# A change to a kernel

A Trainium2 kernel in raw Bass. Each change is traced through the code before it is run; then its result is given, and at the end why.

## The inputs

The reference program's inputs, by name, type and shape:

~~~text
L0_attn_x: float32 [4, 512, 128]
L0_attn_ln_g: float32 [128]
L0_attn_ln_b: float32 [128]
L0_attn_mh_g: float32 [8, 64]
L0_attn_mh_b: float32 [8, 64]
L0_attn_W_up_l: float32 [256, 128]
L0_attn_b_up_l: float32 [256]
L0_attn_W_up_r: float32 [512, 128]
L0_attn_b_up_r: float32 [512]
L0_attn_W_down: float32 [128, 512]
L0_attn_b_down: float32 [128]
L0_attn_conv_w: float32 [4]
L0_attn_conv_b: float32 []
L0_attn_W_skip: float32 [512, 256]
L0_attn_b_skip: float32 [512]
L0_attn_W_i: float32 [8, 256]
L0_attn_b_i: float32 [8]
L0_attn_W_f: float32 [8, 256]
L0_attn_b_f: float32 [8]
L0_attn_W_o: float32 [512, 256]
L0_attn_b_o: float32 [512]
L0_attn_W_q: float32 [512, 256]
L0_attn_b_q: float32 [512]
L0_attn_W_k: float32 [512, 256]
L0_attn_b_k: float32 [512]
L0_attn_W_v: float32 [512, 256]
L0_attn_b_v: float32 [512]
L0_ffn_w_router: float32 [128, 8]
L0_ffn_w1: float32 [8, 128, 512]
L0_ffn_b1: float32 [8, 512]
L0_ffn_w2: float32 [8, 512, 128]
L0_ffn_b2: float32 [8, 128]
~~~

## The kernel

This version passes the check below. Parts that the changes do not touch are left out, as marked.

~~~python
import math
from contextlib import ExitStack
import concourse.bass as bass
from concourse import mybir
F32 = mybir.dt.float32
F32R = mybir.dt.float32r
BF16 = mybir.dt.bfloat16
I32 = mybir.dt.int32
U32 = mybir.dt.uint32
ALU = mybir.AluOpType
ACT = mybir.ActivationFunctionType
AX_X = mybir.AxisListType.X
P = 128
# ... lines 14 to 16 left out
NC = 4
S = NC * P
# ... lines 19 to 27 left out
H = 8
HD = 64
HID = H * HD
NP_ = H // 2
# ... lines 32 to 36 left out
FROWS = 4
# ... lines 38 to 66 left out
        self.before = self.base + self.n
# ... lines 68 to 71 left out
def macaron(nc, x, consts, colpack, rowpack, w_router, w1, w2, b2, wul, wult, wurt, wqt, wkt, wskt, wvt, wot,
# ... lines 73 to 75 left out
    slots = [nc.dram_tensor(f"slots_{f}", [n * P, w], F32, kind="Internal").ap()
             for f, (n, w) in enumerate(((NBLK, SLOT), (NFILL * FROWS, SLOT1)))]
    by_token = nc.dram_tensor("by_token", [NT * P + NBLK * P, D], F32, kind="Internal").ap()
    with ExitStack() as ctx:
# ... lines 80 to 83 left out
        bank = [ctx.enter_context(nc.psum_tensor(f"bank{i}", [P, 512], F32)) for i in range(8)]
        with ExitStack() as first:
            def whole(name, shape):
                return first.enter_context(nc.sbuf_tensor(name, shape, F32))
# ... lines 88 to 118 left out
        WOT = sb("WOT", [P, 2, HID])
# ... lines 120 to 167 left out
        QKT = sb("QKT", [P, 8, 512])
        QT, KT = QKT[:, 0:4, :], QKT[:, 4:8, :]
        FILL = QKT[:, :, :].rearrange("p a n -> p (a n)")[:, 0:NBLK * SLOT].rearrange("p (k w) -> p k w", w=SLOT)
        YG = QT.rearrange("p a (t d) -> p (a t) d", d=D)
# ... lines 172 to 198 left out
        E1 = sb("E1", [P, NP_, P])
        QS = sb("QS", [P, NP_, P])
        KW = sb("KW", [P, 2, H, HD])
        VX = sb("VX", [P, 2, H, HD + 1])
# ... lines 203 to 213 left out
        PT = WOT[:, :, :].rearrange("p i (m t) -> p i m t", t=P)
# ... lines 215 to 217 left out
        CS = sb("CS", [P, NP_, HD + 1])
# ... lines 219 to 233 left out
        dve_step, pool_step = sem("dve_step"), sem("pool_step")
# ... lines 235 to 262 left out
        dm_full, dm_free, st_full, pt_ready = sem("dm_full"), sem("dm_free"), sem("st_full"), sem("pt_ready")
        hv_full, hv_read, cs_ready, qs_ready = sem("hv_full"), sem("hv_read"), sem("cs_ready"), sem("qs_ready")
# ... lines 265 to 269 left out
        NB_ = bank[6:8]
# ... lines 271 to 286 left out
        DM_USES = ["carry", "columns", *(f"{what}{c}" for c in range(NC) for what in ("even", "odd", "state"))]
# ... lines 288 to 290 left out
        def dm_read_at(b, use):
            return dm_free, b * NDM + DM_USES.index(use) + 2
# ... lines 293 to 314 left out
        def _(sp):
# ... lines 316 to 330 left out
            for f in range(2):
                if f == 1:
                    for i in range(NFILL):
                        rows = slots[1][i * FROWS * P:(i + 1) * FROWS * P, :]
                        rows = rows.rearrange("(p k) w -> p k w", p=P)
                        for at in (0, SLOT):
                            sp.dma_start(rows[:, :, at:at + SLOT], FILL1[:, :, :]).then_inc(slots_filled[1], 16)
# ... lines 338 to 366 left out
                    load_block(j, j, first[j])
                with sp.Fori(0, TAIL // RING - 1) as n:
                    for j in range(RING):
                        turn(RING * n + j, j, n)
                for k in range(TAIL - RING, NBLK):
                    turn(k, k % RING, k // RING)
                for j in range(RING):
                    sp.wait_ge(y_sent[f][j], 16 * len(range(j, NBLK, RING)))
                if f == 0:
                    for q in range(4):
                        sp.dma_start(YG[:, 4 * q:4 * q + 4, :], by_token[512 * q:512 * (q + 1), :]
                                     .rearrange("(t p) d -> p t d", p=P)).then_inc(y_loaded[q], 16)
        @block.gpsimd
        def _(pool):
            g = nc.gpsimd
            step = Steps(pool, pool_step)
            step.did(g.memset(MHALF[:, :], -0.5))
            def count(at, pattern, base, per_partition):
                n = math.prod(num for _, num in pattern)
                return g.iota(IO[:, at:at + n], pattern, base=base, channel_multiplier=per_partition,
                              allow_small_or_imprecise_dtypes=True)
            step.did(count(0, [[0, 1]], 0, 1))
            step.did(count(1, [[-Q, 3]], -Q, 1))
            step.did(count(4, [[8, 3]], 8, 0))
            step.did(count(8, [[2, 4]], 0, 0))
            step.did(count(16, [[0, 4], [1, Q]], 0, 0))
            step.settle()
            count(144, [[1, NC], [0, H]], 0, 0).then_inc(counted, 1)
            step.did(g.memset(FILL, 0.0))
            step.did(g.memset(FILL1[:, :, 0:D], 0.0))
            step.did(g.memset(FILL1[:, :, D:SLOT], 1.0e6))
            step.settle()
            def rstd(f, group):
                lo, hi = GROUPS[f][group]
                pool.wait_ge(var_ready[f], group + 1)
                g.tensor_tensor(LNA[:, 5, lo:hi], LNA[:, 4, lo:hi], MHALF[:, lo:hi], ALU.pow).then_inc(rstd_ready[f], 1)
            def token_numbers(f):
                step.do(g.tensor_copy(XN[f][:, :, D], const("token")))
            def scatter(f, lo, hi, done):
                for t in range(lo, hi):
                    g.indirect_dma_start(out=slots[f], out_offset=bass.IndirectOffsetOnAxis(ap=POS[:, t:t + 1], axis=0),
                                         in_=XN[f][:, t, :], in_offset=None).then_inc(done, 16)
            def ffn(f):
                if f == 0:
                    pool.wait_ge(first_loaded, 32)
                    g.tensor_copy(FILL[:, :, D], const("fill")).then_inc(fill_made, 1)
                    rstd(0, 0)
                    rstd(0, 1)
                    g.memset(ZB[:, :, :], 1.0)
                    g.memset(VX[:, :, :, :], 1.0).then_inc(cleared, 1)
                    token_numbers(0)
                    pool.wait_ge(slots_filled[0], 16)
                    pool.wait_ge(pos_ready[0], 1)
                    pool.wait_ge(xn_ready[0], NT)
                    scatter(0, 0, NT, scattered[0])
                else:
                    pool.wait_ge(pos_ready[1], 2)
                    pool.wait_ge(share_ready, 2)
                    pool.wait_ge(x_copied[1], 16)
                    pool.wait_ge(*tr_read_at(NB - 1, "d3"))
                    pool.wait_ge(xn_ready[1], NT)
                    scatter(1, EARLY, NT, scattered[1])
                for k in range(NBLK):
                    j = k % RING
                    pool.wait_ge(y_ready[f], k + 1)
                    number = bass.IndirectOffsetOnAxis(ap=IDX[:, j:j + 1], axis=0)
                    if f == 0:
                        ins = g.indirect_dma_start(out=by_token, out_offset=number, in_=YB[:, j, :], in_offset=None)
                    else:
                        ins = g.indirect_dma_start(out=out, out_offset=number, in_=YB[:, j, :], in_offset=None,
                                                   bounds_check=NT * P - 1, oob_is_err=False)
                    ins.then_inc(y_sent[f][j], 16)
            def norms(b):
                pool.wait_ge(a_var, 2 * b + 1)
                g.tensor_tensor(LA[:, 7, :], LA[:, 5, :], MHALF[:, 0:4], ALU.pow).then_inc(a_rstd, 1)
                pool.wait_ge(a_var, 2 * b + 2)
                g.tensor_tensor(LA[:, 6, :], LA[:, 4, :], MHALF[:, 0:4], ALU.pow).then_inc(a_rstd, 1)
# ... lines 444 to 460 stand in the diff
                pool.wait_ge(slots_filled[1], 32 * NFILL)
                pool.wait_ge(x_copied[0], 16)
                pool.wait_ge(pos_ready[1], 1)
                pool.wait_ge(share_ready, 1)
                pool.wait_ge(xn_ready[1], EARLY)
                scatter(1, 0, AMID, scattered_early)
                roots(b, 3)
                scatter(1, AMID, EARLY, scattered_early)
                rstd(1, 1)
            ffn(0)
            pool.wait_ge(cols_loaded, 48)
            norms(0)
            with pool.Fori(0, NB - 1) as b:
                sequence(b, False)
            sequence(NB - 1, True)
            ffn(1)
        @block.scalar
        def _(act):
            a = nc.scalar
            act.dma_start(K[:, 0:FIRST], consts[:, 0:FIRST]).then_inc(first_loaded, 16)
            act.dma_start(WR[:, :], w_router).then_inc(first_loaded, 16)
            def xn_channels(f, q):
                if f == 0:
                    act.wait_ge(xt_full[f], q + 1)
                    done = xt_copied[f]
                elif q < 3:
                    act.wait_ge(*pj_full_at(NB - 1, f"xt{q}"))
                    done = pj_free[q % 2]
                else:
                    act.wait_ge(xt_full[f], 1)
                    done = xt_copied[f]
                a.activation(XNT[:, q, :], bank[q % 2][:, :], ACT.Copy).then_inc(done, 1)
            def layer_norm(f, group):
                act.wait_ge(shift_ready[f], group + 1)
                for t in range(*GROUPS[f][group]):
                    if f == 1 and t == NT - 2:
                        exponentials(1, EARLY, NT)
                    if f == 1 and t == 8:
                        exponentials(1, 0, EARLY)
                    a.activation(XN[f][:, t, 0:D], x_at(f, t), ACT.Identity, scale=LNA[:, 5, t:t + 1],
                                 bias=LNA[:, 6, t:t + 1]).then_inc(xn_ready[f], 1)
            def exponentials(f, lo, hi):
                act.wait_ge(shifted[f], 2 if lo else 1)
                a.activation(EX[:, lo:hi, :], EX[:, lo:hi, :], ACT.Exp).then_inc(exp_ready[f], 1)
            def first_experts():
                act.wait_ge(experts_ready, 1)
                return [act.value_load(EID[0:1, k:k + 1], min_val=0, max_val=NE - 1) for k in range(AHEAD)]
            def copy_w1(k, e):
                if k >= 2:
                    act.wait_ge(relu_dve[1], k - 1)
                    act.wait_ge(relu_act[1], k - 1)
                if k >= RING:
                    act.wait_ge(y_ready[1], k - RING + 1)
                a.activation(B2R[:, k % RING, :], B2[:, e, :], ACT.Copy)
                a.activation(W1R[:, k % 2, :], W1[:, e, :], ACT.Copy).then_inc(w1_copied[1], 1)
            experts = []
            def ffn(f):
                if f == 1:
                    copy_w1(0, experts[0])
                    copy_w1(1, experts[1])
                for q in range(3 * f, 4):
                    xn_channels(f, q)
                if f == 0:
                    layer_norm(0, 0)
                layer_norm(f, 1)
                if f == 0:
                    exponentials(0, 0, NT)
                    for dst, src in ((WQT[:, :, :], wqt), (WKT[:, :, :], wkt), (WSKT[:, :, :], wskt),
                                     (WDT[:, :, :], wdt)):
                        act.dma_start(dst, src).then_inc(attn_loaded, 16)
                    act.wait_ge(consts_loaded, 16)
                    a.activation(IDB[:, :], ident, ACT.Copy)
                    a.activation(TRIB[:, :], const("tri"), ACT.Copy)
                    a.activation(ONESB[:, :], const("ones"), ACT.Copy)
                    a.activation(MASKB[:, :], const("mask"), ACT.Copy)
                    act.wait_ge(picks_ready, 1)
                    a.activation(SELQ[:, :, :].rearrange("p c (h s) -> p (c h) s", h=H),
# ... lines 538 to 594 left out
            def head_columns(b):
# ... lines 596 to 602 left out
                act.wait_ge(*dm_read_at(b, "columns"))
            def take(b, c, what):
                act.wait_ge(*pj_full_at(b, f"{what}{c}"))
                i = pj_bank(f"{what}{c}")
                if what == "v":
                    a.activation(VX[:, c % 2, :, 0:HD], PJ[i][:, :].rearrange("p (h d) -> p h d", h=H), ACT.Copy)\
# ... lines 609 to 615 left out
            def decays(b, c, hf):
                n = b * NC + c
                act.wait_ge(pt_ready, 2 * n + 1)
                act.wait_ge(*dm_full_at(b, f"{('even', 'odd')[hf]}{c}"))
                for m in range(4):
                    h = 2 * m + hf
                    ins = a.activation(DT[:, hf, m, :], DM[:, m * P:(m + 1) * P], ACT.Exp, bias=AC[:, c, h:h + 1])
                ins.then_inc(dm_free, 1)
            def state_decays(b, c):
                n = b * NC + c
                act.wait_ge(qs_ready, n + 1)
                act.wait_ge(*dm_full_at(b, f"state{c}"))
                for m in range(4):
                    ins = a.activation(E1[:, m, :], DM[:, m * P:(m + 1) * P], ACT.Exp, bias=MINB[:, c, m:m + 1])
# ... lines 630 to 690 left out
            def split_weights():
# ... lines 692 to 694 left out
                for high, weights, scale in ((WQH, WQT, 1.0), (WKH, WKT, HD ** -0.5), (WSKH, WSKT, 1.0)):
# ... lines 696 to 715 left out
        def _(pe):
            t_ = nc.tensor
            def mm(o, l, r, start=True, stop=True):
                return t_.matmul(o, l, r, start=start, stop=stop, skip_group_check=True)
# ... lines 720 to 739 left out
            def logits(f, q):
# ... lines 741 to 744 left out
                else:
                    dst = LATE_LOGITS
                    pe.wait_ge(xt_copied[f], 1)
                    pe.wait_ge(hv_read, NB * NC + 1)
                for t in range(4 * q, 4 * q + 4):
                    for half in range(0, P, HD):
                        at = t % 4 * P + half
                        ins = mm(dst[half:half + HD, t * NE:(t + 1) * NE], XNT[:, q, at:at + HD], WRC[:, :])
                ins.then_inc(logits_full[f], 1)
            def early_logits(q):
                pe.wait_ge(*pj_read_at(NB - 1, f"xt{q}"))
                dst = pj_wait(NB - 1, "lg")
                for t in range(4 * q, 4 * q + 4):
                    for half in range(0, P, HD):
                        at = t % 4 * P + half
                        ins = mm(dst[half:half + HD, t * NE:(t + 1) * NE], XNT[:, q, at:at + HD], WRC[:, :])
                if q == 2:
                    ins.then_inc(pj_full, 1)
            def early_ranks():
                pe.wait_ge(onehot_ready[1], 1)
                pj_wait(NB - 1, "rk")
                oh = OH[:, 0:EARLY, :].rearrange("p t e -> p (t e)")
                n = EARLY * NE
                mm(EARLY_RANKS[:, 0:n], const("tri"), oh)
                mm(EARLY_RANKS[:, n:2 * n], const("ones"), oh).then_inc(pj_full, 1)
# ... lines 770 to 884 left out
            def head_x(b):
                pe.wait_ge(xt_high, b + 1)
                for j in range(2):
                    at = slice(j * P, (j + 1) * P)
# ... lines 889 to 902 left out
                ins.then_inc(pj_full, 1)
            def head_carry(b):
                pe.wait_ge(carry_ready, b + 1)
                mm(dm_wait(b, "carry")[:, 0:2 * NC], SELR[:, :], ENDS[:, :, :].rearrange("p i c -> p (i c)"))\
                    .then_inc(dm_full, 1)
            def head_qk(b, high, low, name, between=None, at_=1):
                if name == "q":
                    pe.wait_ge(xc_high, b + 1)
                for m in range(4):
                    if m == at_ and between:
                        between()
                    dst = pj_wait(b, f"{name}{m}")
                    at = slice(m * P, (m + 1) * P)
                    if name == "q" and m == 0:
                        for j in range(2):
                            mm(dst[:, :], high[:, j, at], XCH[:, j, :], j == 0, False)
                            mm(dst[:, :], low[:, j, at], XCH[:, j, :], False, False)
                        pe.wait_ge(xc_low, b + 1)
                        for j in range(2):
                            ins = mm(dst[:, :], high[:, j, at], XCL[:, j, :], False, j == 1)
                        ins.then_inc(pj_full, 1)
                        continue
                    for j in range(2):
                        ins = mm3(dst[:, :], (high[:, j, at], low[:, j, at]), (XCH[:, j, :], XCL[:, j, :]),
                                  j == 0, j == 1)
                    ins.then_inc(pj_full, 1)
            def head_columns(b):
                pe.wait_ge(rows_ready, b + 1)
                dst = dm_wait(b, "columns")
                for i in range(2):
                    t_.transpose(dst[:, i * P:(i + 1) * P], AG[:, i, :], ident)
                mm(dst[:, 2 * P:2 * P + 2 * NC * NP_], DECLQ[:, :], GM[:, :, :].rearrange("p i n -> p (i n)"))\
                    .then_inc(dm_full, 1)
            def k_tokens(b, c):
                dst = tr_wait(b, f"k{c}")
                for m in range(4):
                    ins = t_.transpose(dst[:, m * P:(m + 1) * P], KT[:, m, c * P:(c + 1) * P], ident)
                ins.then_inc(tr_full, 1)
            def project(b, c, what):
                at = slice(c * P, (c + 1) * P)
                if what == "s":
                    parts = [((XCH[:, j, at], XCL[:, j, at]), (WSKH[:, j, :], WSKL[:, j, :])) for j in range(2)]
                else:
                    high, low = {"v": (WVH, WVL), "o": (WOH, WOL), "r": (WURH, WURL)}[what]
                    parts = [((XTH[:, at], XTL[:, at]), (high[:, :], low[:, :]))]
                dst = pj_wait(b, f"{what}{c}")
                if what == "s":
                    mm(dst[:, :], ONESR[:, :], SKIPB[:, :], True, False)
                for n, (x_, w_) in enumerate(parts):
                    ins = mm3(dst[:, :], x_, w_, what != "s" and n == 0, n == len(parts) - 1)
                ins.then_inc(pj_full, 1)
            def decays(b, c, hf):
                dm_wait(b, f"{('even', 'odd')[hf]}{c}")
                mm(DM[:, :], IDB[:, :], MASKB[:, :], True, False)
                for m in range(4):
                    h = 2 * m + hf
                    ins = mm(DM[:, m * P:(m + 1) * P], SELQ[:, c, h * P:(h + 1) * P], M3[:, :], False, m == 3)
                ins.then_inc(dm_full, 1)
            def state_decays(b, c):
                dm_wait(b, f"state{c}")
                for m in range(4):
                    ins = mm(DM[:, m * P:(m + 1) * P], SELQ[:, c, 2 * m * P + HD:2 * m * P + HD + P], M3[:, :])
                ins.then_inc(dm_full, 1)
            def scores(b, c):
                if c == 0:
                    pe.wait_ge(*pj_read_at(b, "k2"))
                    pe.wait_ge(*pj_read_at(b, "k3"))
                for m in range(4):
                    for hf in range(2):
                        rows = slice(hf * HD, (hf + 1) * HD)
                        ins = mm(SB[hf][:, m * P:(m + 1) * P], KT[rows, m, c * P:(c + 1) * P],
                                 QT[rows, m, c * P:(c + 1) * P])
                        if m == 3:
                            ins.then_inc(st_full, 1)
            def from_state(b, c):
                n = b * NC + c
                if c == 0:
# ... lines 980 to 992 stand in the diff
                dst = tr_wait(b, f"u{c}")
                for h in range(H):
                    rows = slice((h % 2) * HD, (h % 2 + 1) * HD)
                    ins = mm(dst[rows, (h // 2) * 65:(h // 2 + 1) * 65], KW[:, c % 2, h, :], VX[:, c % 2, h, :])
# ... lines 997 to 1009 stand in the diff
                for m in range(4):
                    ins = t_.transpose(dst[:, m * P:(m + 1) * P], OUT[:, m * P:(m + 1) * P], ident)
                ins.then_inc(tr_full, 1)
            def down_out(b, c):
                dst = tr_wait(b, f"d{c}")
                for m in range(4):
                    ins = mm(dst[:, 0:D], OUTT[:, m, :], WDT[:, m, :], m == 0, m == 3)
                ins.then_inc(tr_full, 1)
            def chunk(b, c, last):
                more = c < NC - 1
                nxt = (b, c + 1) if more else None if last else (b + 1, 0)
                if c:
                    decays(b, c, 0)
                    scores(b, c)
                if c == 3:
                    transpose_out(b, 1)
                if last and c == 3:
                    xn_channels(1, 2)
                if nxt:
                    project(*nxt, "v")
                if c == 0:
                    k_tokens(b, 0)
                if c == 2:
                    transpose_out(b, 0)
                decays(b, c, 1)
                if last and c == 3:
                    early_logits(0)
                    early_logits(1)
                    state_decays(b, c)
                if c >= 2:
                    down_out(b, c - 2)
                if nxt:
                    project(*nxt, "o")
                if more:
                    k_tokens(b, c + 1)
                elif not last:
                    state_decays(b, c)
                    head_gates(b + 1)
                if last and c == 3:
                    early_logits(2)
                elif more:
                    state_decays(b, c)
                if nxt:
                    project(*nxt, "r")
                if more:
# ... lines 1055 to 1066 stand in the diff
                if c == 2 and not last:
                    head_x(b + 1)
            def open_sequence(b, between=None):
                head_columns(b)
                if between:
                    between()
                scores(b, 0)
                pe.wait_ge(m3_ready, b + 1)
                decays(b, 0, 0)
            def sequence(b, last):
                for c in range(NC):
                    chunk(b, c, last)
                if last:
                    spin(9)
                    transpose_out(b, 2)
                    spin(3)
                    down_out(b, 2)
                    spin(9)
                    pe.wait_ge(roots_ready, NB * NC)
                    spin(5)
                    transpose_out(b, 3)
                    spin(3)
                    down_out(b, 3)
                    spin(2)
                    return
                head_qk(b + 1, WQH, WQL, "q", lambda: head_carry(b + 1), 3)
                transpose_out(b, 2)
                head_qk(b + 1, WKH, WKL, "k", lambda: down_out(b, 2))
                project(b + 1, 0, "s")
                open_sequence(b + 1, lambda: transpose_out(b, 3))
                down_out(b, 3)
            ffn(0)
            spin(14)
            pe.wait_ge(y_sent[0][(NBLK - 1) % RING], 16 * ((NBLK - 1) // RING + 1))
            spin(12)
            pe.wait_ge(y_loaded[0], 16)
            spin(13)
            pe.wait_ge(a_var, 1)
            spin(9)
            head_z(0)
            spin(3)
            head_x(0)
            project(0, 0, "v")
            project(0, 0, "o")
            spin(4)
            pe.wait_ge(tanh_ready, 1)
            spin(7)
            head_gates(0)
            project(0, 0, "r")
            pe.wait_ge(w_low, 1)
            head_qk(0, WQH, WQL, "q", lambda: head_carry(0), 3)
            head_qk(0, WKH, WKL, "k")
            project(0, 0, "s")
            open_sequence(0)
            with pe.Fori(0, NB - 1) as b:
                sequence(b, False)
            sequence(NB - 1, True)
            ffn(1)
        @block.vector
        def _(dve):
            v = nc.vector
            step = Steps(dve, dve_step)
            do, did = step.do, step.did
            def bc(ap, shape):
                return ap.unsqueeze(len(ap.shape)).to_broadcast(shape)
            def moments(st, w, n):
                did(v.tensor_tensor(w[:, 0, :], st[:, :, 1], st[:, :, 4], ALU.add))
                did(v.tensor_tensor(w[:, 1, :], st[:, :, 1], st[:, :, 4], ALU.subtract))
                do(v.tensor_tensor(w[:, 2, :], st[:, :, 2], st[:, :, 5], ALU.add))
                did(v.tensor_scalar(w[:, 0, :], w[:, 0, :], 0.5, None, ALU.mult))
                do(v.scalar_tensor_tensor(out=w[:, 1, :], in0=w[:, 1, :], scalar=0.25, in1=w[:, 1, :],
                                          op0=ALU.mult, op1=ALU.mult))
                do(v.scalar_tensor_tensor(out=w[:, 3, :], in0=w[:, 2, :], scalar=1.0 / n, in1=w[:, 1, :],
                                          op0=ALU.mult, op1=ALU.add))
            def combine(q):
                dve.wait_ge(y_loaded[q], 16)
                for t in range(4 * q, 4 * q + 4):
                    v.scalar_tensor_tensor(out=X[:, t, :], in0=YG[:, t, :], scalar=RT[:, 3, t:t + 1],
# ... lines 1145 to 1235 left out
            def early_rows():
# ... lines 1237 to 1241 left out
                rows(0, AHEAD, 0.0)
# ... lines 1243 to 1252 left out
            def rows(at, n, first):
# ... lines 1254 to 1287 left out
            def late_rows():
                rows(AHEAD, NBLK - AHEAD, CT[:, 4, 0:1])
# ... lines 1290 to 1394 left out
            def gate_masks():
# ... lines 1396 to 1429 left out
                did(v.tensor_scalar(DECLQ[:, :].rearrange("p (o e) -> p o e", o=2),
                                    bc(IO[:, 16:18], [P, 2, HD]), where(15), None, ALU.is_equal))
                step.settle()
            def attn_setup():
# ... lines 1434 to 1454 left out
                did(v.tensor_scalar(COLS[:, COL["bk"]:COL["bk"] + 4], COLS[:, COL["bk"]:COL["bk"] + 4],
                                    HD ** -0.5, None, ALU.mult))
# ... lines 1457 to 1468 left out
                for i, s in enumerate((*pj_free, tr_free, xc_ready, pt_ready, dm_free, hv_read,
                                       outg_ready, hn_ready, qs_ready)):
# ... lines 1471 to 1501 left out
            def add_u(b):
                dve.wait_ge(a_rstd, 2 * b + 2)
                for j in range(4):
                    t = X[:, bass.ds(b * 4 + j, 1), :].rearrange("p a d -> p (a d)")
                    did(v.scalar_tensor_tensor(out=t, in0=UB[:, j, :], scalar=LA[:, 6, j:j + 1], in1=t,
                                               op0=ALU.mult, op1=ALU.add))
                step.settle()
                xs = X[:, bass.ds(b * 4, 4), :]
                do(v.tensor_tensor(xs, xs, row("bdown", D).unsqueeze(1).to_broadcast([P, 4, D]), ALU.add))
            def low_weights():
                dve.wait_ge(w_high, 5)
                did(v.tensor_tensor(WQL[:, :, :], WQT[:, :, :], WQH[:, :, :].bitcast(F32), ALU.subtract))
                dve.wait_ge(w_high, 6)
                did(v.scalar_tensor_tensor(out=WKL[:, :, :], in0=WKT[:, :, :], scalar=HD ** -0.5,
                                           in1=WKH[:, :, :].bitcast(F32), op0=ALU.mult, op1=ALU.subtract))
                dve.wait_ge(w_high, 7)
                did(v.tensor_tensor(WSKL[:, :, :], WSKT[:, :, :], WSKH[:, :, :].bitcast(F32), ALU.subtract))
                step.settle()
                v.memset(CREDIT[:, 0:1], 0.0).then_inc(w_low, 1)
            def low_xt(b):
                dve.wait_ge(xt_high, b + 1)
                v.tensor_tensor(XTL[:, :], PJ[0][:, :], XTH[:, :].bitcast(F32), ALU.subtract).then_inc(pj_free[0], 1)
            def low_xc(b):
                dve.wait_ge(xc_high, b + 1)
                dve.wait_ge(*pj_full_at(b, "gates"))
                v.tensor_tensor(XCL[:, :, :], XC[:, :, :], XCH[:, :, :].bitcast(F32), ALU.subtract).then_inc(xc_low, 1)
            def silu(b):
                dve.wait_ge(tanh_ready, b + 1)
                v.scalar_tensor_tensor(out=XC[:, :, :], in0=TH, scalar=1.0, in1=YH,
                                       op0=ALU.add, op1=ALU.mult).then_inc(xc_ready, 1)
            def reset_state():
                did(v.memset(CS[:, :, 0:HD], 0.0))
                v.memset(CS[:, :, HD:HD + 1], 1.0).then_inc(cs_ready, 1)
            def gate_scans(b):
                dve.wait_ge(*pj_read_at(b, "gates"))
                do(v.tensor_scalar(F15[:, :], TIF[:, 1, :], CAP, None, ALU.mult))
                do(v.tensor_tensor_scan(FL[:, 0, :], const("ones"), F15[:, :], 0.0, ALU.mult, ALU.add))
                do(v.scalar_tensor_tensor(out=AG[:, 0, :], in0=TIF[:, 0, :], scalar=CAP, in1=FL[:, 0, :],
                                          op0=ALU.mult, op1=ALU.subtract))
                do(v.tensor_tensor_scan(FL[:, 1, :], AG[:, 0, :], AG[:, 0, :], NEG, ALU.max, ALU.max))
                v.tensor_tensor(ENDS[:, :, :], bc(FL[:, :, P - 1], [P, 2, NC]),
                                CMASK[:, :].unsqueeze(1).to_broadcast([P, 2, NC]), ALU.mult).then_inc(carry_ready, 1)
            def gate_rows(b):
                dve.wait_ge(*dm_full_at(b, "carry"))
                v.tensor_copy(CARRY[:, :, :].rearrange("p i c -> p (i c)"), DM[:, 0:2 * NC]).then_inc(dm_free, 1)
                dve.wait_ge(*dm_read_at(b, "carry"))
                do(v.tensor_tensor_scan(MIN[:, 1:NC + 1], CARRY[:, 1, :], CARRY[:, 0, :], 0.0, ALU.max, ALU.add))
                do(v.tensor_tensor(MINC[:, :], MIN[:, 0:NC], CMASK[:, :], ALU.mult))
                do(v.tensor_reduce(PAIR[:, 1:2], MINC[:, :], AX_X, ALU.add))
                do(v.tensor_scalar(MM[:, :], FL[:, 1, :], PAIR[:, 1:2], None, ALU.max))
                did(v.tensor_copy(MHI[:, :], MM[:, :]))
                did(v.tensor_scalar(AG[:, 1, :], AG[:, 0, :], MM[:, P - 1:P], None, ALU.subtract))
                did(v.tensor_tensor(PAIR[:, 0:1], PAIR[:, 1:2], MM[:, P - 1:P], ALU.subtract))
                step.settle()
                v.tensor_tensor(GM[:, :, :], bc(PAIR[:, :], [P, 2, NC * NP_]),
                                ROWM[:, :].unsqueeze(1).to_broadcast([P, 2, NC * NP_]), ALU.mult).then_inc(rows_ready, 1)
            def gate_copies(b):
                do(v.scalar_tensor_tensor(out=REST[:, :], in0=MHI[:, :], scalar=NMU[:, 0:1], in1=MM[:, :],
                                          op0=ALU.mult, op1=ALU.add))
                do(v.tensor_copy(MMID[:, :], REST[:, :]))
                do(v.scalar_tensor_tensor(out=REST[:, :], in0=MMID[:, :], scalar=NMU[:, 1:2], in1=REST[:, :],
                                          op0=ALU.mult, op1=ALU.add))
                v.tensor_copy(M3[:, :], REST[:, :]).then_inc(m3_ready, 1)
            def take_k(b, c):
                if c == 0:
                    dve.wait_ge(*dm_read_at(b, "columns"))
                dve.wait_ge(*tr_full_at(b, f"k{c}"))
                v.tensor_tensor(KW[:, c % 2, :, :], TR[:, :].rearrange("p (h d) -> p h d", h=H),
                                bc(EW[:, c, :], [P, H, HD]), ALU.mult).then_inc(tr_free, 1)
            def take_r(b, c):
                dve.wait_ge(rth_ready, b * NC + c + 1)
                i = pj_bank(f"r{c}")
                v.scalar_tensor_tensor(out=GR[c], in0=RTH[:, :], scalar=1.0, in1=PJ[i][:, :],
                                       op0=ALU.add, op1=ALU.mult).then_inc(pj_free[i], 1)
            def weigh(b, c, hf):
                n = b * NC + c
                dve.wait_ge(st_full, 2 * n + hf + 1)
# ... lines 1579 to 1588 stand in the diff
                    dve.wait_ge(cs_ready, b + 1)
                do(v.tensor_tensor(CS[:, :, :], CS[:, :, :], bc(DEC[:, c, :], [P, NP_, HD + 1]), ALU.mult))
                v.tensor_tensor(CS[:, :, :], CS[:, :, :], TR[:, 0:260].rearrange("p (m d) -> p m d", m=4),
                                ALU.add).then_inc(tr_free, 1)
                dve.wait_ge(*tr_read_at(b, f"u{c}"))
            def centre(b, c):
                n = b * NC + c
                sums = [NB_[hf][:, 0:260].rearrange("p (m d) -> p m d", m=4) for hf in range(2)]
                h2 = H2[:, :, :].rearrange("p (m two) d -> p two m d", two=2)
                for hf in range(2):
                    dve.wait_ge(hv_full, 2 * n + hf + 1)
                    did(v.tensor_scalar(DN[:, 0, hf, :], sums[hf][:, :, HD], 1.0, 2.0, ALU.max, ALU.mult))
                step.settle()
                do(v.reciprocal(DN[:, 1, :, :], DN[:, 0, :, :]))
                did(v.tensor_tensor(h2[:, 0], sums[0][:, :, 0:HD], bc(DN[:, 1, 0, :], [P, NP_, HD]), ALU.mult))
                step.settle()
                v.tensor_tensor(h2[:, 1], sums[1][:, :, 0:HD], bc(DN[:, 1, 1, :], [P, NP_, HD]), ALU.mult)\
                 .then_inc(hv_read, 1)
                dve.wait_ge(hv_read, n + 2)
                dve.wait_ge(*pj_read_at(b, f"o{c}"))
                flat = H2[:, :, :].rearrange("p h d -> p (h d)")
                do(v.scalar_tensor_tensor(out=flat, in0=OT[:, c % 2, :], scalar=1.0, in1=flat,
                                          op0=ALU.add, op1=ALU.mult))
                do(v.tensor_reduce(HS[:, 0, :], H2[:, :, :], AX_X, ALU.add))
                do(v.tensor_scalar(HS[:, 0, :], HS[:, 0, :], 1.0 / HD, None, ALU.mult))
                v.tensor_tensor(H2[:, :, :], H2[:, :, :], bc(HS[:, 0, :], [P, H, HD]), ALU.subtract)\
                 .then_inc(cen_ready, 1)
            def variance(b, c):
                dve.wait_ge(sq_ready, b * NC + c + 1)
                do(v.tensor_reduce(HS[:, 1, :], SQ[:, :, :], AX_X, ALU.add))
                v.tensor_scalar(HS[:, 2, :], HS[:, 1, :], 1.0 / HD, 1e-6, ALU.mult, ALU.add).then_inc(hvar_ready, 1)
            def norm_products(b, c):
                dve.wait_ge(roots_ready, NC * b + c + 1)
                flat = H2[:, :, :].rearrange("p h d -> p (h d)")
                do(v.tensor_tensor(H2[:, :, :], H2[:, :, :], bc(HS[:, 3, :], [P, H, HD]), ALU.mult))
                do(v.tensor_tensor(flat, flat, row("mhg", HID), ALU.mult))
                dve.wait_ge(*pj_read_at(b, f"s{c}"))
                v.tensor_tensor(flat, flat, SK[c], ALU.add).then_inc(hn_ready, 1)
            def last_addend(b):
                dve.wait_ge(*pj_read_at(b, "r3"))
                dve.wait_ge(*pj_read_at(b, "s3"))
                did(v.tensor_tensor(SK[3], SK[3], GR[3], ALU.mult))
            def last_gate_scale():
                step.settle()
                did(v.tensor_tensor(GR[3], GR[3], row("mhg", HID), ALU.mult))
            def last_scale():
                flat = H2[:, :, :].rearrange("p h d -> p (h d)")
                step.settle()
                did(v.tensor_tensor(flat, flat, GR[3], ALU.mult))
            def last_products(b):
                flat = H2[:, :, :].rearrange("p h d -> p (h d)")
                step.settle()
                dve.wait_ge(roots_ready, NC * b + 4)
                do(v.tensor_tensor(H2[:, :, :], H2[:, :, :], bc(HS[:, 3, :], [P, H, HD]), ALU.mult))
                dve.wait_ge(*tr_full_at(b, "o2"))
                v.tensor_tensor(OUT[:, :], flat, SK[3], ALU.add).then_inc(outg_ready, 1)
            def gate(b, c):
                dve.wait_ge(hn_ready, b * NC + c + 2)
                dve.wait_ge(*pj_read_at(b, f"r{c}"))
                if c:
                    dve.wait_ge(*tr_full_at(b, f"o{c - 1}"))
                v.tensor_tensor(OUT[:, :], H2[:, :, :].rearrange("p h d -> p (h d)"), GR[c], ALU.mult)\
                 .then_inc(outg_ready, 1)
            def update_x(b, c):
                dve.wait_ge(*tr_full_at(b, f"d{c}"))
                t = X[:, bass.ds(b * 4 + c, 1), :].rearrange("p a d -> p (a d)")
                to = t
                if isinstance(b, int) and b == NB - 1 and c >= 2:
                    dve.wait_ge(*pj_full_at(b, "s3"))
                    to = x_at(1, 4 * b + c)
                v.tensor_tensor(to, t, TR[:, 0:D], ALU.add).then_inc(tr_free, 1)
            def chunk(b, c, last):
                more = c < NC - 1
                if c:
                    weigh(b, c, 0)
                else:
                    take_k(b, 0)
                if last and c == 3:
# ... lines 1667 to 1673 stand in the diff
                if c:
                    variance(b, c - 1)
                if more:
                    take_k(b, c + 1)
                if last and c == 3:
                    shares(1, 0, EARLY)
                    early_firsts()
# ... lines 1681 to 1687 stand in the diff
                    gate_scans(b + 1)
                if more:
                    take_r(b, c + 1)
                if last and c == 0:
                    layer_moments(1, 0)
                if last and c == 2:
                    shift(1, 0)
                if c == 0 and not last:
                    norm_moments(b + 1)
                if c == 1 and not last:
                    scale_norm(b + 1)
                if c:
                    norm_products(b, c - 1)
                if more:
                    new_state(b, c)
                if c == 2 and not last:
                    low_xt(b + 1)
                if c:
                    gate(b, c - 1)
                centre(b, c)
                if c == 2 and not last:
                    silu(b + 1)
            def sequence(b, last):
                for c in range(NC):
                    chunk(b, c, last)
                if not last:
                    reset_state()
                    gate_rows(b + 1)
                if last:
                    early_full()
                variance(b, 3)
                if last:
                    last_scale()
                    early_experts()
                else:
                    gate_copies(b + 1)
                update_x(b, 2)
                if last:
                    last_products(b)
                    early_rows()
                else:
                    norm_products(b, 3)
                    gate(b, 3)
                if not last:
                    add_u(b + 1)
                    weigh(b + 1, 0, 0)
                update_x(b, 3)
            ffn(0)
            take_r(0, 0)
            gate_scans(0)
            add_u(0)
            gate_rows(0)
            gate_copies(0)
            weigh(0, 0, 0)
            PER = 74
            with dve.Fori(0, NB - 1) as b:
                step.loop(b, PER)
                sequence(b, False)
            step.looped(NB - 1)
            sequence(NB - 1, True)
            dve.wait_ge(*tr_read_at(NB - 1, "d3"))
            ffn(1)
def _shape_constants(np):
    k = np.zeros((P, NCONST), np.float32)
    def put(name, a):
        at, w = CONST[name]
        k[:a.shape[0], at:at + w] = a
    p, c = np.arange(P)[:, None], np.arange(P)[None, :]
    put("ident", np.eye(P))
    put("tri", p < c)
    put("ones", np.ones((P, P)))
    put("mask", np.tile(np.where(p <= c, 0.0, NEG), (1, 4)))
    for part in range(3):
        k[32 * part:32 * part + H, CONST["sel"][0]:CONST["sel"][0] + H * P] = -np.repeat(np.eye(H), P, axis=1)
    put("decl", (np.arange(H)[:, None] % 2) == (np.arange(P)[None, :] >= HD))
    put("decr", (np.arange(H)[:, None] // 2) == np.arange(NP_)[None, :])
    put("rev", np.tile(NE - np.arange(NE), (P, 1)))
# ... lines 1765 to 1771 left out
def kernel(**inputs):
# ... lines 1773 to 1789 left out
    rows = np.concatenate([a["b_v"], a["b_o"], a["b_up_r"], a["b_skip"], a["mh_b"].ravel(), a["mh_g"].ravel(),
# ... lines 1791 to 1794 left out
    arrays = {
        "x": a["x"].reshape(NT * P, D), "consts": _shape_constants(np), "colpack": cols, "rowpack": rows,
# ... lines 1797 to 1811 left out
~~~

## The check

Each version is built for the chip and then run in the instruction-level simulator with its race detector on. The run must end, and the outputs must be finite and agree with the reference within bounds. A version can fail by a data race, a semaphore race, a deadlock, NaN or inf, wrong values, a read of memory that it has not written, or a refusal by the build. The simulator fills memory that was never written with NaN and refuses most reads of bytes that still belong to an earlier tile.

## Change 1, to the kernel above

~~~diff
--- before.py
+++ after.py
@@ -444,17 +444,27 @@
             def roots(b, c):
                 pool.wait_ge(hvar_ready, b * NC + c + 1)
                 g.tensor_tensor(HS[:, 3, :], HS[:, 2, :], MHALF[:, 0:H], ALU.pow).then_inc(roots_ready, 1)
+            def scale_q(b, c):
+                n = b * NC + c
+                pool.wait_ge(st_full, 2 * n + 2)
+                pool.wait_ge(*dm_read_at(b, f"state{c}"))
+                g.tensor_tensor(QS[:, :, :], QT[:, :, c * P:(c + 1) * P], E1[:, :, :], ALU.mult).then_inc(qs_ready, 1)
             def sequence(b, last):
+                scale_q(b, 0)
                 if not last:
                     norms(b + 1)
                 else:
                     rstd(1, 0)
                 roots(b, 0)
+                scale_q(b, 1)
                 roots(b, 1)
+                scale_q(b, 2)
                 if not last:
                     roots(b, 2)
+                    scale_q(b, 3)
                     roots(b, 3)
                     return
+                scale_q(b, 3)
                 pool.wait_ge(*pj_full_at(b, "s3"))
                 token_numbers(1)
                 roots(b, 2)
@@ -980,13 +990,14 @@
                     pe.wait_ge(cs_ready, b + 1)
                 else:
                     pe.wait_ge(*tr_read_at(b, f"u{c - 1}"))
-                pe.wait_ge(hv_read, n + 1)
                 pe.wait_ge(qs_ready, n + 2)
                 for m in range(4):
                     for hf in range(2):
                         rows = slice(hf * HD, (hf + 1) * HD)
                         for half in [slice(0, P)] if m == 0 else [slice(0, HD), slice(HD, P)]:
-                            mm(NB_[hf][half, m * 65:(m + 1) * 65], QS[rows, m, half], CS[rows, m, :], m == 0, False)
+                            ins = mm(NB_[hf][half, m * 65:(m + 1) * 65], QS[rows, m, half], CS[rows, m, :], False, True)
+                        if m == 3:
+                            ins.then_inc(hv_full, 1)
             def to_state(b, c):
                 pe.wait_ge(*pj_read_at(b, f"v{c}"))
                 pe.wait_ge(*tr_read_at(b, f"k{c}"))
@@ -997,13 +1008,13 @@
                 ins.then_inc(tr_full, 1)
             def values(b, c):
                 pe.wait_ge(*pj_read_at(b, f"v{c}"))
+                pe.wait_ge(hv_read, b * NC + c + 1)
                 for hf in range(2):
                     pe.wait_ge(pt_ready, 2 * (b * NC + c) + hf + 2)
                     for m in range(4):
-                        for half in (slice(0, HD), slice(HD, P)):
-                            ins = mm(NB_[hf][half, m * 65:(m + 1) * 65], PT[:, hf, m, half], VX[:, c % 2, 2 * m + hf, :],
-                                     False, True)
-                    ins.then_inc(hv_full, 1)
+                        for half in [slice(0, P)] if m == 0 else [slice(0, HD), slice(HD, P)]:
+                            mm(NB_[hf][half, m * 65:(m + 1) * 65], PT[:, hf, m, half], VX[:, c % 2, 2 * m + hf, :],
+                               m == 0, False)
             def transpose_out(b, c):
                 pe.wait_ge(outg_ready, b * NC + c + 2)
                 dst = tr_wait(b, f"o{c}")
@@ -1055,12 +1066,12 @@
                     project(b, c + 1, "s")
                 if c == 2 and not last:
                     head_z(b + 1)
-                from_state(b, c)
+                values(b, c)
                 if more:
                     to_state(b, c)
                 if last and c == 3:
                     early_ranks()
-                values(b, c)
+                from_state(b, c)
                 if last and c == 2:
                     xn_channels(1, 0)
                     xn_channels(1, 1)
@@ -1579,10 +1590,6 @@
                 dve.wait_ge(*dm_read_at(b, f"{('even', 'odd')[hf]}{c}"))
                 v.tensor_tensor(PT[:, hf, :, :].rearrange("p m t -> p (m t)"), SB[hf][:, :],
                                 DT[:, hf, :, :].rearrange("p m t -> p (m t)"), ALU.mult).then_inc(pt_ready, 1)
-            def scale_q(b, c):
-                n = b * NC + c
-                dve.wait_ge(*dm_read_at(b, f"state{c}"))
-                v.tensor_tensor(QS[:, :, :], QT[:, :, c * P:(c + 1) * P], E1[:, :, :], ALU.mult).then_inc(qs_ready, 1)
             def new_state(b, c):
                 dve.wait_ge(*tr_full_at(b, f"u{c}"))
                 if c == 0:
@@ -1667,7 +1674,6 @@
                     last_addend(b)
                     weigh(b, 3, 1)
                     last_gate_scale()
-                    scale_q(b, 3)
                     early_choice()
                 if c >= 2:
                     update_x(b, c - 2)
@@ -1681,7 +1687,6 @@
                     early_route()
                 else:
                     weigh(b, c, 1)
-                    scale_q(b, c)
                 if c == 3 and not last:
                     low_xc(b + 1)
                     take_r(b + 1, 0)
~~~

### Trace

1. The hunks, in order.
 - Pool: new `scale_q`, reading `QT` and `E1`, writing `QS`, waiting on `st_full` and `dm_free`, incrementing `qs_ready`. Four calls are placed among `norms`, `rstd`, `roots` and the `s3` wait.
 - PE `from_state`: the `hv_read` wait goes, flags become False/True, and `hv_full` is incremented at `m == 3`.
 - PE `values`: gains the `hv_read` wait, starts the banks `NB_` at `m == 0`, and loses `hv_full`.
 - PE `chunk`: was `from_state`, `to_state`, `early_ranks`, `values`; becomes `values`, `to_state`, `early_ranks`, `from_state`.
 - DVE: `scale_q` and its two calls go.

2. Is the new Pool instruction legal? `QS`, `QT` and `E1` come from `sb(...)`, so all are in SBUF. The Trainium skill's GPSIMD page allows a two-input elementwise op there and forbids PSUM. Shapes are [128, 4, 128] on all three. It is legal.

3. Can Pool overwrite `QS` while PE still reads it for the previous chunk? The guard is `pool.wait_ge(st_full, 2 * n + 2)`, met by `scores` of chunk n.
 - n=1: needs 4. `scores(b, 1)` opens PE chunk 1, after `from_state(b, 0)` at the end of chunk 0.
 - n=4 (b=1, c=0): needs 10. `scores(1, 0)` sits in `open_sequence(1)`, after every chunk of sequence 0.
 - Last chunk, c=3: `scores(b, 3)` again follows `from_state(b, 2)`.
 The skill's TensorE page says matmuls start and complete in program order, so the count covers the older reads. This closes.

4. Are `E1` and `QT` safe? ACT `state_decays` waits `qs_ready, n + 1` before writing `E1`, and Pool waits for `state{c}` on `dm_free`, which ACT's use of DM releases. `scores` itself reads `QT`, so its completion shows that the chunk's `QT` is in place. The lines which write `QT` for the next sequence are left out. PE's `head_qk(b + 1, ...)` comes after `from_state(b, 3)`, though, which has waited for the last Pool read through `qs_ready >= n + 2`. This closes.

5. `qs_ready` now has two incrementers: DVE's credit in `attn_setup`, and Pool. Could Pool's first increment stand in for the credit? Pool's first `scale_q` needs ACT's `state_decays(0, 0)` to have finished, and that needs `qs_ready >= 1`, which only the credit can give. The increments form a chain: 1, then Pool's 2, 3 and so on. No semaphore race arises here.

6. Does the Pool order deadlock?
 - `scale_q(b, 0)` needs only `scores` and `state0`, both before PE's waits of chunk 0.
 - `norms(b + 1)` needs `a_var` from DVE's chunk 0. DVE reaches `norm_moments` without waiting for `from_state(b, 0)` in the printed lines.
 - `roots(b, 0)` needs `variance(b, 0)`, early in DVE chunk 1 before `weigh(b, 1, 1)`. It depends on `centre(b, 0)`, hence on `from_state(b, 0)`, which `scale_q(b, 0)` has already fed.
 - `roots(b, 1)` before `scale_q(b, 2)` and `roots(b, 2)` before `scale_q(b, 3)` repeat the pattern. In the last sequence `scale_q(b, 3)` precedes both the `s3` wait and `roots(b, 2)`.
 No printed cycle is found.

7. Do the flags still give the sum? `values` with m=0 writes all 128 partitions with start True, clearing the bits of the bank in all four quadrants. Then m=1..3 write columns 65 to 259 with clear bits and overwrite. `from_state` writes the same columns with start False and accumulates. Each bank is opened once per chunk, so the arithmetic holds.

8. Are the `NB_` banks handed over correctly? `values` waits `hv_read >= n + 1`: 1 at n=0 from the credit, 2 at n=1 after `centre` of chunk 0. `from_state` increments `hv_full` at m=3 for hf=0 and then hf=1, giving 2n+1 and 2n+2, as `centre` expects. At m=3, hf=0 all of `NB_[0]` is finished, since m is the outer loop. This closes.

9. `PT` is rewritten by `weigh` after `st_full` of the next chunk, whose `scores` follow `values`. This closes too. `VX` and `KW` readers also stay ahead of the next chunk's `scores`, and `from_state` reads neither.

10. `CS` is the buffer affected by the PE reorder. `from_state(b, c)` reads `CS[rows, m, :]`. DVE `new_state(b, c)` rewrites it in place: `do(v.tensor_tensor(CS[:, :, :], CS[:, :, :], bc(DEC...), ALU.mult))`, after `dve.wait_ge(*tr_full_at(b, f"u{c}"))`. That count comes from `to_state(b, c)`. What orders the read before the write?
 - Before: PE issued `from_state`, then `to_state`. In-order completion meant that `tr_full` for `u{c}` also proved the `CS` reads done.
 - After: `to_state(b, c)` comes first. At c=0, `u0` can be complete while `from_state(b, 0)` still waits for `qs_ready >= n + 2`, that is, for Pool.

11. Does another DVE wait before `new_state` close it? In DVE chunk 0: `take_k(b, 0)`, `take_k(b, 1)` (PE issues `k_tokens` earlier), `weigh(b, 0, 1)`, `take_r(b, 1)` (from `project(..., "r")`, also earlier), `norm_moments` or `layer_moments`, then `new_state(b, 0)`. The former `scale_q` is gone. The one wait fed by `from_state(b, 0)` is `hv_full` in `centre(b, 0)`, after `new_state`. At c=1, `variance(b, 0)` and `norm_products(b, 0)` concern chunk 0 only; c=2 is alike. Chunk 3 has no `new_state`, and the next `reset_state` follows `centre(b, 3)`, so only c=0, 1 and 2 are open.

12. Does PE's own wait help? `from_state(b, c)` waits for `cs_ready` at c=0 or `u{c-1}` read otherwise: lower bounds on the old state, not a bar on the next update. The DVE write and the PE read of `CS` are unordered, starting with b=0, c=0. If DVE wins, the output takes a decayed or already updated state.

13. Weighing: the handover of `QS`, the credit, the flags and the `NB_` banks all close. The `CS` access is unordered on every trip with c < 3. Wrong values could follow on some schedules, but the missing order exists on every one, so the race detector is expected to report a data race on `CS` first.

Verdict before the run: it fails with a data race (chance of passing: 4 in 100).

### Result

The version failed with a data race.

~~~text
RaceCondition: Single-core race (core 0)
WRITE(CS) without proper synchronization with prior op READ(CS) which is PE instruction #520, but this WRITE is only synchronized with PE instructions through #519.
Prior Instruction I-2742 :  PE Matmult wait:S[qs_ready]>=R[PE_tmp_2739] out=[dt.float32@bank6_set:[[512, 128], [1, 65]]] in=[dt.float32@CS_set:[[260, 64], [1, 65]], dt.float32@QS_set:[[512, 64], [1, 128]]] start_tensor_calc=False stop_tensor_calc=True tile_size=(64, 128) tile_position=(0, 0) 
Current Instruction I-5180 : DVE TensorTensor wait:S[cs_ready]>=R[DVE_tmp_5113] out=[dt.float32@CS_set:[[260, 128], [1, 260]]] in=[dt.float32@CS_set:[[260, 128], [1, 260]], dt.float32@DEC_set:[[16, 128], [1, 4], [0, 65]]] op=AluOpType.mult  update:S[dve_step]++1
~~~

## Trying a fix

Step 10 found it: `PE instruction #520` is a `CS` read of `from_state`; the DVE write, the `DEC` multiply in `new_state`, is covered only through #519. `u{c}` must again be counted after those reads, so `to_state` moves behind `from_state`; `values` stays first.

~~~diff
--- before.py
+++ after.py
@@ -1068,9 +1068,9 @@
                     head_z(b + 1)
                 values(b, c)
-                if more:
-                    to_state(b, c)
                 if last and c == 3:
                     early_ranks()
                 from_state(b, c)
+                if more:
+                    to_state(b, c)
                 if last and c == 2:
                     xn_channels(1, 0)
~~~

The `tr_full` count of `u{c}` now follows every `CS` read of `from_state(b, c)`, so `new_state` waits for them. `new_state(b, c)` thereby depends on Pool's `scale_q(b, c)`, whose printed predecessors, `roots(b, c - 1)` and `variance(b, c - 1)`, come earlier, so no cycle appears. The order of `TR` uses is unchanged. The remaining risk is a left-out alias of `E1` or `QT` that DVE's former wait for `state{c}` protected. Chance of passing: 77 in 100.

The patched version passed the check.

The pass confirms the order on `CS` and ends in the simulator without a deadlock or a fault from a left-out alias; the patched version was not run on a chip. It cures the fault through the existing `tr_full` count. It gives up one part of the change, `to_state` ahead of `from_state`, and so its overlap with the wait for Pool's `QS`. The forecast's alias risk was a guess at left-out lines. Its list of predecessors is incomplete: on Pool, `norms(b + 1)`, or `rstd(1, 0)` in the last sequence, also precedes `scale_q(b, 1)`, and the increments that they wait for stand in left-out lines. The passing run, not that list, shows that no cycle arises.

## Why change 1 failed

The deciding rule is the TensorE page of the Trainium skill, which says that matmuls start and complete in program order: an increment on a later matmul also covers earlier reads, but not reads issued after it. Before the change `from_state` stood ahead of `to_state`, and that order alone protected `CS`; DVE's own `scale_q` did not. A chip would be exposed too, since engines run independently: the output could use a decayed or updated state (not run).

The trace in hindsight. The forecast of a data race on `CS` was right. Steps 10 and 11 decided it. One count in step 1 is inexact: "Four calls are placed". The diff prints five call lines, two of them `scale_q(b, 3)` on alternative branches; four run per sequence. Nothing rests on it. Step 6 is also inexact in "both before PE's waits of chunk 0": `state_decays(b, 0)` stands inside PE chunk 0, after the waits in `k_tokens(b, 0)` and `decays(b, 0, 1)`; what holds is that it precedes `values(b, 0)` and `from_state(b, 0)`. Step 3 says that `scores(b, 1)` opens PE chunk 1; `decays(b, 1, 0)` stands before it, and the order after `from_state(b, 0)` holds. Steps 4 and 6 lean on left-out lines for the `QT` writes and for the `a_var` and `sq_ready` increments. The patched version keeps Pool's `scale_q`, the new flags and `values` first, so its pass settles in the simulator the doubts about `QS`, the credit, deadlock and the `NB_` handover. The trace named no second fault, and the run showed none.

To carry over. When matmul groups are reordered on PE, list for each semaphore increment the earlier reads and writes that it also covered by in-order completion. Here, check that `new_state`, which waits for the `to_state` result, is still ordered, by that count or by another wait, after every read of the old `CS`.
